# Group-norm statistics moved from the `side` PSUM bank to spare columns of `maxes`, with the head-1 score loads and x loads issued earlier and several per-unit steps reordered

A Trainium2 kernel in raw Bass, reviewed for correctness before it was run.

## The reference

~~~python
import numpy as np
import jax
import jax.numpy as jnp
def _softmax(x, axis=-1):
    return jax.nn.softmax(x, axis=axis)
def _gelu(x):
    return jax.nn.gelu(x, approximate=True)
def _silu(x):
    return jax.nn.silu(x)
def _sigmoid(x):
    return jax.nn.sigmoid(x)
def _layernorm(x, axis=-1, eps=1e-5):
    m = jnp.mean(x, axis=axis, keepdims=True)
    v = jnp.var(x, axis=axis, keepdims=True)
    return (x - m) / jnp.sqrt(v + eps)
def _scatter_add(tgt, idx, src, axis=0):
    return tgt.at[idx].add(src)
def _segment_sum(src, seg, n):
    return jax.ops.segment_sum(src, seg, n)
kernel_name = 'mk_conv_seq_d1_conv_nchw512_1da565'
def setup_inputs(seed: int = 0):
    np.random.seed(seed)
    _w = jnp.asarray
    def _rec_inputs():
        import jax
        import jax.numpy as jnp
        _gk = jax.random.key(seed)
        x = 7.22e-05 + 1 * jax.random.normal(jax.random.fold_in(_gk, 1), (16, 512, 32, 32), jnp.float32)
        return x
    x = _rec_inputs()
    def _L0_conv_setup():
        import jax, jax.numpy as jnp
        import numpy as np
        NUM_HEADS = 8
        NUM_GROUPS = 32
        EPS = 1e-05
        def group_norm(x, w, b):
            B, C, H, W = x.shape
            xg = x.reshape(B, NUM_GROUPS, -1)
            mean = xg.mean(axis=-1, keepdims=True)
            var = xg.var(axis=-1, keepdims=True)
            xg = (xg - mean) * jax.lax.rsqrt(var + EPS)
            return xg.reshape(B, C, H, W) * w[None, :, None, None] + b[None, :, None, None]
        key = jax.random.key(seed)
        ks = jax.random.split(key, 3)
        B, C, H, W = (16, 512, 32, 32)
        x = jax.random.normal(ks[0], (B, C, H, W), dtype=jnp.float32)
        norm_w = jnp.ones((C,), jnp.float32)
        norm_b = jnp.zeros((C,), jnp.float32)
        qkv_w = jax.random.normal(ks[1], (3 * C, C), dtype=jnp.float32) * C ** (-0.5)
        qkv_b = jnp.zeros((3 * C,), jnp.float32)
        proj_w = jax.random.normal(ks[2], (C, C), dtype=jnp.float32) * C ** (-0.5)
        proj_b = jnp.zeros((C,), jnp.float32)
        return {'x': x, 'norm_w': norm_w, 'norm_b': norm_b, 'qkv_w': qkv_w, 'qkv_b': qkv_b, 'proj_w': proj_w, 'proj_b': proj_b}
    _L0_conv_all = _L0_conv_setup()
    _L0_conv_in = {k: v for k, v in _L0_conv_all.items() if k in ('norm_w', 'norm_b', 'qkv_w', 'qkv_b', 'proj_w', 'proj_b', )}
    del _L0_conv_all
    return {
        "x": x,
        "L0_conv_norm_w": _L0_conv_in["norm_w"],
        "L0_conv_norm_b": _L0_conv_in["norm_b"],
        "L0_conv_qkv_w": _L0_conv_in["qkv_w"],
        "L0_conv_qkv_b": _L0_conv_in["qkv_b"],
        "L0_conv_proj_w": _L0_conv_in["proj_w"],
        "L0_conv_proj_b": _L0_conv_in["proj_b"],
    }
def reference(x, L0_conv_norm_w, L0_conv_norm_b, L0_conv_qkv_w, L0_conv_qkv_b, L0_conv_proj_w, L0_conv_proj_b):
    import jax
    import jax.numpy as jnp
    def _L0_conv_ref(x, norm_w, norm_b, qkv_w, qkv_b, proj_w, proj_b):
        import jax, jax.numpy as jnp
        import numpy as np
        NUM_HEADS = 8
        NUM_GROUPS = 32
        EPS = 1e-05
        def group_norm(x, w, b):
            B, C, H, W = x.shape
            xg = x.reshape(B, NUM_GROUPS, -1)
            mean = xg.mean(axis=-1, keepdims=True)
            var = xg.var(axis=-1, keepdims=True)
            xg = (xg - mean) * jax.lax.rsqrt(var + EPS)
            return xg.reshape(B, C, H, W) * w[None, :, None, None] + b[None, :, None, None]
        B, C, H, W = x.shape
        nh, hd = (NUM_HEADS, C // NUM_HEADS)
        L = H * W
        h = group_norm(x, norm_w, norm_b)
        qkv = jnp.einsum('oc,bcl->bol', qkv_w, h.reshape(B, C, L)) + qkv_b[None, :, None]
        qkv = qkv.reshape(B, 3, nh, hd, L)
        qkv = jnp.transpose(qkv, (1, 0, 2, 4, 3))
        q, k, v = (qkv[0], qkv[1], qkv[2])
        scale = hd ** (-0.5)
        attn = jax.nn.softmax(jnp.einsum('bnqd,bnkd->bnqk', q, k) * scale, axis=-1)
        h = jnp.einsum('bnqk,bnkd->bnqd', attn, v)
        h = jnp.transpose(h, (0, 1, 3, 2)).reshape(B, C, L)
        h = jnp.einsum('oc,bcl->bol', proj_w, h) + proj_b[None, :, None]
        return h.reshape(B, C, H, W) + x
    def _gn(v, G=32, eps=1e-5):
        B_, C_, H_, W_ = v.shape
        g = v.reshape(B_, G, C_ // G, H_, W_)
        m = jnp.mean(g, axis=(2, 3, 4), keepdims=True)
        s = jnp.var(g, axis=(2, 3, 4), keepdims=True)
        return ((g - m) / jnp.sqrt(s + eps)).reshape(v.shape)
    def _ln_c(v, eps=1e-6):
        m = jnp.mean(v, axis=1, keepdims=True)
        s = jnp.var(v, axis=1, keepdims=True)
        return (v - m) / jnp.sqrt(s + eps)
    def _ln_t(v, eps=1e-5):
        m = jnp.mean(v, axis=-1, keepdims=True)
        s = jnp.var(v, axis=-1, keepdims=True)
        return (v - m) / jnp.sqrt(s + eps)
    def _to_tokens(v):
        B_, C_, H_, W_ = v.shape
        return v.reshape(B_, C_, H_ * W_).transpose(0, 2, 1)
    def _from_tokens(t, like):
        B_, C_, H_, W_ = like.shape
        return t.transpose(0, 2, 1).reshape(B_, C_, H_, W_)
    x = _L0_conv_ref(x, L0_conv_norm_w, L0_conv_norm_b, L0_conv_qkv_w, L0_conv_qkv_b, L0_conv_proj_w, L0_conv_proj_b)
    return x
_drawn_inputs = setup_inputs
def setup_inputs(seed=0):
    import zlib
    import numpy as np
    out = dict(_drawn_inputs(seed))
    spreads = {'L0_conv_norm_w': (1.0, 0.2),
     'L0_conv_norm_b': (0.0, 0.1),
     'L0_conv_qkv_b': (0.0, 0.1),
     'L0_conv_proj_b': (0.0, 0.1)}
    factors = {}
    for name, (base, spread) in spreads.items():
        noise = np.random.default_rng([zlib.crc32(name.encode()), seed]).standard_normal(out[name].shape)
        drawn = base * np.exp(spread * noise) if base else spread * noise
        out[name] = jnp.asarray(drawn.astype(out[name].dtype))
    for name, factor in factors.items():
        out[name] = (out[name] * factor).astype(out[name].dtype)
    return out
~~~

## The kernel before

This version passed the check below.

Parts that the change does not touch are left out, as marked.

~~~python
from contextlib import ExitStack
import numpy as np
import concourse.bass as bass
from concourse import mybir
ALU = mybir.AluOpType
ACT = mybir.ActivationFunctionType
AX_X = mybir.AxisListType.X
F32 = mybir.dt.float32
F16 = mybir.dt.float16
P = 128
GROUPS = 32
EPS = 1e-5
TINY = 1e-30
P_SHIFT = 6.0 * float(np.log(2.0))
M_SCALE = 64.0
INV_SCALE = 4096.0
def ds(start, size):
    return bass.ds(start, size)
def build_attention_block(nc, x, norm_w, norm_b, qkv_w, qkv_b, proj_w, proj_b, ident_in, group_in, out):
    B, C, H, W = x.shape
    L = H * W
    HEADS = 8
    D = C // HEADS
    CT = C // P
    LT = L // P
    PAIRS = HEADS // 2
    T = B * PAIRS
    HALF = L // 2
    UNITS = LT
    ROWS = 3 * C + C
    RT = ROWS // P
    SCALE = float(D) ** -0.5
    assert D == 64 and HALF == 512 and CT == 4 and LT == 8 and PAIRS == CT
    Q0, Q1, K0, K1, V0, V1, O0, O1 = range(8)
    def side_uses(t):
        return 6 + 6 * t if isinstance(t, int) and t < PAIRS else 8 * t - 2
    EARLY_TILE = {3: 1, 4: 3, 5: 5, 6: 7}
    LATE_TILE = {2: 0, 3: 2, 4: 4, 5: 6}
    x_tiles = x.rearrange("b (t p) h w -> (b t) p (h w)", p=P)
    out_tiles = out.rearrange("b (t p) h w -> (b t) p (h w)", p=P)
    value_rows = nc.dram_tensor("value_rows", [2, C], F32, kind="Internal").ap()
    with ExitStack() as ctx:
        def sb(name, shape, dt=F32):
            return ctx.enter_context(nc.sbuf_tensor(name, shape, dt))
        def sem(name):
            return ctx.enter_context(nc.semaphore(name))
# ... lines 47 to 110 left out
        NORM_W, NORM_B, V_BIAS, V_SCALE = range(4)
        score = [ctx.enter_context(nc.psum_tensor(f"score{i}", [P, 2, HALF], F32)) for i in range(2)]
        maxes = ctx.enter_context(nc.psum_tensor("maxes", [P, L], F32))
        pv = ctx.enter_context(nc.psum_tensor("pv", [P, HALF], F32))
        side = ctx.enter_context(nc.psum_tensor("side", [P, HALF], F32))
# ... lines 116 to 197 left out
        LAST_USES = side_uses(T - 1) + 2
        @block.sync
        def _(sp):
# ... lines 201 to 208 left out
            sp.dma_start(ident[:], ident_in).then_inc(s_setup_in, 16)
            sp.dma_start(group_mean[:], group_in).then_inc(s_setup_in, 16)
            qkv_rows = qkv_w.rearrange("(t p) c -> p t c", p=P)
            sp.dma_start(row_homes[0].rearrange("p (t c) -> p t c", c=C), qkv_rows[:, 0:8, :]).then_inc(s_w_in, 16)
# ... lines 213 to 221 left out
            sp.dma_start(rows[:, V_BIAS, :], value_rows[1:2, :].to_broadcast([P, C])).then_inc(s_vscale_in, 16)
            def load_x(m):
                sp.dma_start(x_norm[:], x_tiles[ds(m, 1), :, :].rearrange("a p l -> p (a l)")).then_inc(s_xn, 16)
            for m in range(CT + 1):
                if m:
                    wait_passed(s_hlo, m)
                load_x(m)
            def load_scores(par):
                r = slice(D * par, D * par + D)
                sp.dma_start(q_a[par][0:D, :], qk[r, 0, 0, :]).then_inc(s_load_a[par], 16)
# ... lines 232 to 237 left out
                sp.dma_start(v_head[par][:], v_new[:, par, :, :]).then_inc(s_load_v[par], 16)
            def shift(g, par):
                r = slice(D * par, D * par + D)
                for qh in range(2):
                    wait_passed(s_oraw, 2 * g + qh + 1)
                    cols = slice(qh * HALF, (qh + 1) * HALF)
                    sp.dma_start(o_sum[r, cols], o_raw[qh][0:D, :]).then_inc(s_oshift[qh], 16)
                    sp.dma_start(o_part[r, cols], o_raw[qh][D:P, :]).then_inc(s_oshift[qh], 16)
            def load_residual(t):
                wait_passed(s_yx, 2 + 2 * (t - PAIRS))
                for qh in range(2):
                    sp.dma_start(x_res[qh][:], x_tiles[ds(t - PAIRS, 1), :, qh * HALF : (qh + 1) * HALF].rearrange("a p l -> p (a l)")).then_inc(s_res[qh], 16)
            def store(t):
                for qh in range(2):
                    wait_passed(s_yx, 2 + 2 * (t - PAIRS) + qh + 1)
                    sp.dma_start(out_tiles[ds(t - PAIRS, 1), :, qh * HALF : (qh + 1) * HALF].rearrange("a p l -> p (a l)"), y_tile[qh][:]).then_inc(s_out[qh], 16)
            wait_passed(s_qklo, 2 + 4)
            load_scores(0)
            wait_passed(s_vlo, 2)
            load_values(0)
            def pair(t, before, after, qkv, norm, proj):
                g = 2 * t
                if before:
                    wait_passed(s_exp, UNITS * g)
                load_scores(1)
                if before:
                    wait_passed(s_pfree, 4 + UNITS * g)
                load_values(1)
                if norm:
                    wait_passed(s_hlo, t + CT + 1)
                    load_x(t + CT + 1)
                if proj:
                    load_residual(t)
                if before:
                    shift(g - 1, 1)
                if after:
                    wait_passed(s_qklo, 2 + 4 * (t + 2))
                    wait_passed(s_exp, UNITS * (g + 1))
                    load_scores(0)
                wait_passed(s_olo, t + 1)
                wait_passed(s_ohi, t + 1)
                shift(g, 0)
                if after:
                    wait_passed(s_vlo, 2 * (t + 2))
                    wait_passed(s_pfree, 4 + UNITS * (g + 1))
                    load_values(0)
                if proj:
                    store(t)
            def flush():
                shift(HEADS * B - 1, 1)
                with sp.Fori(T, T + PAIRS) as t:
                    load_residual(t)
                    store(t)
            steps(sp, pair, flush)
            for i in range(2):
                sp.wait_ge(s_out[i], 16 + 16 * T)
        @block.tensor
        def _(pe):
            pe.wait_ge(s_setup_in, 16 * 6)
            for t in range(RT):
                pe.wait_ge(s_wrow, t + 1)
                if t >= 2:
                    pe.wait_ge(s_wlo, t - 1)
                for c in range(CT):
                    mm = pe.transpose(score[t % 2][:, 0, c * P : (c + 1) * P], w_row(t)[:, c * P : (c + 1) * P], ident[:])
                mm.then_inc(s_wt, 1)
            pe.wait_ge(s_wlo, RT)
            pe.wait_ge(s_consts, 1)
            def group_product(m):
                pe.wait_ge(s_stats, m + 1)
                pe.matmul(side[:, 0:1], group_mean[:], mean_var[:, 0:1], start=True, stop=True).then_inc(s_gmean, 1)
            def group_spread(m):
                pe.wait_ge(s_spread, m + 1)
                pe.matmul(side[:, 1:2], group_mean[:], spread[:], start=True, stop=True).then_inc(s_gvar, 1)
            for m in range(CT + 1):
                group_product(m)
                group_spread(m)
            pe.wait_ge(s_vareps, CT + 1)
            def half_of_products(w0, rhs_hi, rhs_lo, slot, qh, part):
                cols = slice(qh * HALF, (qh + 1) * HALF)
                for c in range(2 * part, 2 * part + 2):
                    r_hi, r_lo = (r[:, ds(slot + c, 1), cols].rearrange("p a l -> p (a l)") for r in (rhs_hi, rhs_lo))
                    pe.matmul(side[:], w_hi[:, c, ds(w0, P)], r_hi, start=(c == 0), stop=False)
                    pe.matmul(side[:], w_hi[:, c, ds(w0, P)], r_lo, start=False, stop=False)
                    mm = pe.matmul(side[:], w_lo[:, c, ds(w0, P)], r_hi, start=False, stop=(c == CT - 1))
                return mm
            def value_products(pair_of, slot, vh, part):
                for lt in range(4 * vh + 2 * part, 4 * vh + 2 * part + 2):
                    dst = side[:, (lt % 4) * P : (lt % 4 + 1) * P]
                    for c in range(CT):
                        hh, hl = (h[:, ds(slot + c, 1), lt * P : (lt + 1) * P].rearrange("p a l -> p (a l)") for h in (h_hi, h_lo))
                        wh, wl = (w[:, c, ds(2 * C + P * pair_of, P)] for w in (w_hi, w_lo))
# ... lines 330 to 333 left out
            def side_product(uses, target, group, part):
                if part == 0:
                    pe.wait_ge(s_side_free, uses + group + 1)
                slot = CT * ((target // CT) % 2) if isinstance(target, int) else CT * ((target >> 2) & 1)
                of = target % CT if isinstance(target, int) else target & 3
                if group in (V0, V1):
                    mm = value_products(of, slot, group - V0, part)
                elif group in (O0, O1):
                    mm = half_of_products(3 * C + P * of, o_hi, o_lo, slot, group - O0, part)
                else:
                    mm = half_of_products((C if group >= K0 else 0) + P * of, h_hi, h_lo, slot, group % 2, part)
                if part == 1:
                    mm.then_inc(s_side_full, 1)
            def max_tile(g, par, t):
                if t == 0:
                    pe.wait_ge(s_load_a[par], 64 * (g // 2 + 1) if isinstance(g, int) else 64 * (g >> 1) + 64)
                else:
                    pe.wait_ge(s_maxed, LT * g + t)
                for half in range(2):
                    mm = pe.matmul(maxes[:, half * HALF : (half + 1) * HALF], q_a[par][:, t * P : (t + 1) * P],
                                   k_a[par][:, half * HALF : (half + 1) * HALF], start=True, stop=True)
                mm.then_inc(s_max, 1)
            def max_rows(g, par):
# ... lines 357 to 359 left out
                mm.then_inc(s_mrow, 1)
            def scores(t, par, j):
                g = 2 * t + par
                qh, kp = divmod(j, 4)
                if j == 0:
                    pe.wait_ge(s_load_b[par], 32 * (t + 1))
                    pe.wait_ge(s_mrows, g + 1)
                pe.wait_ge(s_free[j % 2], UNITS // 2 * g + j // 2 + 1)
                cols = slice(qh * HALF, (qh + 1) * HALF)
                for i in range(2):
                    keys = slice((2 * kp + i) * P, (2 * kp + i + 1) * P)
                    pe.matmul(score[j % 2][:, i, :], k_a[par][:, keys], q_a[par][:, cols], start=True, stop=False)
                    mm = pe.matmul(score[j % 2][:, i, :], k_b[par][0 : D + 2, keys], q_b[par][0 : D + 2, cols], start=False, stop=True)
                mm.then_inc(s_full[j % 2], 1)
            def values(g, par, j):
                kp = j % 4
                if j == 0:
                    pe.wait_ge(s_load_v[par], 16 * (g // 2 + 1) if isinstance(g, int) else 16 * (g >> 1) + 16)
                if kp == 0 and not (isinstance(g, int) and g == 0 and j == 0):
                    pe.wait_ge(s_oraw, 2 * g + j // 4)
                pe.wait_ge(s_plo, 4 + UNITS * g + j + 1)
                for i in range(2):
                    v = v_head[par][:, 2 * kp + i, :]
# ... lines 383 to 385 left out
            def softmax_sums(g):
                pe.wait_ge(s_keylo, 2 + 2 * (g + 1))
                for t in range(LT):
                    for part in range(2):
                        mm = pe.matmul(maxes[:, 8 + t : 9 + t], key_parts[t // 4][:, part, (t % 4) * P : (t % 4 + 1) * P], ones[:],
                                       start=(part == 0), stop=(part == 1))
                mm.then_inc(s_z, 1)
            def inverse_rows(g):
                pe.wait_ge(s_invparts, g + 1)
                for t in range(LT):
                    for part in range(2):
                        mm = pe.matmul(maxes[:, t * P : (t + 1) * P], inv_parts[:, part, t : t + 1].to_broadcast([P, P]), ident16[:],
                                       start=(part == 0), stop=(part == 1))
                mm.then_inc(s_invrow, 1)
            pe.wait_ge(s_hlo, CT)
            for group in range(6):
                for part in range(2):
                    side_product(0, 0, group, part)
            pe.wait_ge(s_hlo, CT + 1)
            for t in range(LT):
                max_tile(0, 0, t)
            max_rows(0, 0)
            def pair(t, before, after, qkv, norm, proj):
                for par in range(2):
                    g = 2 * t + par
                    previous = before or par == 1
                    following = after or par == 0
                    for j in range(UNITS):
                        if j == 0:
                            if previous:
                                values(g - 1, 1 - par, UNITS - 2)
                            if norm and par == 1:
                                pe.wait_ge(s_side_free, side_uses(t) + V0 + 1)
                                group_product(t + CT + 1)
                            scores(t, par, j)
                        else:
                            scores(t, par, j)
                            if j >= 2:
                                values(g, par, j - 2)
                            elif previous:
                                values(g - 1, 1 - par, UNITS - 1)
                        if j == 2 and previous:
                            inverse_rows(g - 1)
                        if j == UNITS - 1 and following:
                            max_rows(g + 1, 1 - par)
                        group = (UNITS * par + j) // 2
                        if norm and group == V1 and j % 2 == 0:
                            pe.wait_ge(s_side_free, side_uses(t) + V1 + 1)
                            group_spread(t + CT + 1)
                        if following and j in EARLY_TILE:
                            max_tile(g + 1, 1 - par, EARLY_TILE[j])
                        if norm and group in (V0, V1) and j % 2 == 0:
                            if group == V0:
                                pe.wait_ge(s_dve, 3 * (t + CT + 1) + 1)
                            else:
                                pe.wait_ge(s_vareps, t + CT + 2)
                        if group in (Q0, V0) and j == 0 and qkv:
                            pe.wait_ge(s_hlo, CT * ((t + 1) >> 2) + CT)
                            pe.sem_inc(s_passed["pe"], 1)
                        if group < O0 and qkv:
                            side_product(side_uses(t), t + 1, group, j % 2)
                        if group >= O0 and proj:
                            if group == O0 and j % 2 == 0:
                                pe.wait_ge(s_olo, 1 + t)
                                pe.wait_ge(s_ohi, 1 + t)
                            side_projection(t, group, j % 2, qkv)
                        if following and j in LATE_TILE:
                            if LATE_TILE[j] == 0 and previous:
                                pe.wait_ge(s_denom, g)
                            max_tile(g + 1, 1 - par, LATE_TILE[j])
                        if j == 1 and previous:
                            softmax_sums(g - 1)
            def side_projection(t, group, part, after_qkv):
                uses = proj_uses(t, after_qkv) - O0
                side_product(uses, t - PAIRS, group, part)
            def flush():
                g = HEADS * B - 1
                for j in range(2):
                    values(g, 1, UNITS - 2 + j)
                softmax_sums(g)
                inverse_rows(g)
                pe.wait_ge(s_olo, 1 + T)
                pe.wait_ge(s_ohi, 1 + T)
                with pe.Fori(0, CT) as c:
                    for group in (O0, O1):
                        for part in range(2):
                            side_product(LAST_USES + 2 * c - O0, T - PAIRS + c, group, part)
            steps(pe, pair, flush)
        @block.scalar
        def _(act):
            for i in range(2):
                act.sem_inc(s_free[i], 1)
            act.sem_inc(s_side_free, 1)
            for t in range(RT):
                act.wait_ge(s_wt, t + 1)
                act.activation(w_hi[:, :, t * P : (t + 1) * P], score[t % 2][:, 0, :].rearrange("p (c r) -> p c r", c=CT),
                               ACT.Copy).then_inc(s_whi, 1)
            def slot_of(m):
                return ds(m % (2 * CT) if isinstance(m, int) else m & (2 * CT - 1), 1)
            def normed_high(m):
                act.wait_ge(s_xnorm, m + 1)
# ... lines 487 to 490 left out
            def side_out(uses, target, group):
                act.wait_ge(s_side_full, uses + group + 1)
                if group in (V0, V1):
                    vh = group - V0
                    if not (isinstance(target, int) and target == 0):
                        act.wait_ge(s_load_v[1], 16 * target)
                    act.activation(v_new[:, :, 4 * vh : 4 * vh + 4, 0:D], side[:].rearrange("p (t n d) -> p n t d", t=4, n=2),
                                   ACT.Copy).then_inc(s_vhi, 1)
                    return
                of = target % CT if isinstance(target, int) else target & 3
                column = ds((PAIRS if group >= K0 else 0) + of, 1)
                act.wait_ge(s_qklo, 4 * target + group + 1)
                act.sem_inc(s_passed["act"], 1)
                act.activation(qk_full[group % 2][:], side[:], ACT.Identity, bias=qk_bias[:, column],
                               scale=qk_scale[:, column]).then_inc(s_qkfull, 1)
                act.wait_ge(s_qkfull, 4 * target + group + 1)
# ... lines 507 to 512 left out
            def projected(uses, t, qh):
# ... lines 514 to 516 left out
                r = 3 * CT + (t % CT if isinstance(t, int) else t & 3)
                act.activation(y_tile[qh][:], side[:], ACT.Identity, bias=bias[:, ds(r, 1)], scale=row_scale[:, ds(r, 1)]).then_inc(s_y, 1)
                act.wait_ge(s_y, 2 * (t - PAIRS) + qh + 1)
                act.sem_inc(s_side_free, 1)
            def exponentials(t, par, j):
                g = 2 * t + par
                u = UNITS * g + j
                act.wait_ge(s_full[j % 2], UNITS // 2 * g + j // 2 + 1)
                act.wait_ge(s_plo, u + 1)
                act.wait_ge(s_keysum, u + 1)
                act.activation(prob[j % 4], score[j % 2][:], ACT.Exp, bias=exp_bias[:, 0:1], scale=SCALE).then_inc(s_exp, 1)
                act.wait_ge(s_exp, u + 1)
                act.sem_inc(s_free[j % 2], 1)
                act.wait_ge(s_pfree, u + 1)
# ... lines 531 to 535 left out
            def max_rows(g, par):
                act.wait_ge(s_mrow, g + 1)
                act.activation(q_b[par][D : D + 2, :], maxes[0:2, :], ACT.Copy).then_inc(s_mrows, 1)
            def output(g, qh):
                act.wait_ge(s_pfree, 4 + 4 * (2 * g + qh + 1))
                act.wait_ge(s_oshift[qh], 32 * g + 32)
                act.activation(o_raw[qh][:], pv[:], ACT.Copy).then_inc(s_oraw, 1)
            def denominators(g, par):
                act.wait_ge(s_invrow, g + 1)
                if par == 0:
                    act.wait_ge(s_omul, g // 2 + 1 if isinstance(g, int) else (g >> 1) + 1)
                r = slice(D * par, D * par + D)
                act.activation(denom[r, :], maxes[r, :], ACT.Copy, scale=1.0 / INV_SCALE).then_inc(s_denom, 1)
            def output_high(q):
                act.wait_ge(s_omul, 1 + q + 1)
# ... lines 551 to 554 left out
            max_rows(0, 0)
            def pair(t, before, after, qkv, norm, proj):
                for par in range(2):
                    g = 2 * t + par
# ... lines 559 to 595 left out
        def _(dve):
# ... lines 597 to 613 left out
            def fold(t, bias_row, scale_row):
                link(dve.tensor_tensor_reduce(denom[:, 0:C], w_row(t), rows[:, bias_row, :], 1.0, 0.0,
                                              ALU.mult, ALU.add, bias_w[:, t : t + 1]))
                link(dve.tensor_tensor(w_row(t), w_row(t), rows[:, scale_row, :], ALU.mult))
                link(dve.tensor_reduce(row_max[:, t : t + 1], w_row(t), AX_X, ALU.max, apply_absolute_value=True))
            def scale_rows(t0, t1, with_bias):
                r = slice(t0, t1)
                link(dve.tensor_tensor(bias[:, r], bias_w[:, r], bias_in[:, r], ALU.add))
                if with_bias:
                    link(dve.tensor_scalar(bias_abs[:, r], bias[:, r], -1.0, None, ALU.mult))
                    link(dve.tensor_tensor(bias_abs[:, r], bias_abs[:, r], bias[:, r], ALU.max))
                    link(dve.tensor_tensor(row_max[:, r], row_max[:, r], bias_abs[:, r], ALU.max))
                link(dve.tensor_scalar(row_scale[:, r], row_max[:, r], TINY, None, ALU.max))
                link(dve.reciprocal(row_inv[:, r], row_scale[:, r]))
            def low_rows(t):
# ... lines 629 to 631 left out
            def split_rows(t0, t1):
                for t in range(t0, t1):
                    dve.tensor_scalar(w_row(t), w_row(t), row_inv[:, t : t + 1], None, ALU.mult).then_inc(s_wrow, 1)
                    if t > t0:
                        low_rows(t - 1)
                low_rows(t1 - 1)
            for t in range(3 * CT):
                fold(t, NORM_B, NORM_W)
            scale_rows(0, 2 * CT, True)
            scale_rows(2 * CT, 3 * CT, False)
            dve.sem_inc(s_vscale, 1)
            link(dve.tensor_tensor(qk_scale[:, 0:PAIRS], row_scale[:, 0:PAIRS], row_scale[:, PAIRS : 2 * PAIRS], ALU.mult))
            link(dve.memset(qk_scale[:, PAIRS:], 1.0))
            link(dve.tensor_tensor(qk_bias[:, 0:PAIRS], bias[:, 0:PAIRS], row_scale[:, PAIRS : 2 * PAIRS], ALU.mult))
            link(dve.tensor_tensor(qk_bias[:, PAIRS:], bias[:, PAIRS : 2 * PAIRS], row_inv[:, PAIRS : 2 * PAIRS], ALU.mult))
            split_rows(0, 3 * CT)
            dve.wait_ge(s_vscale_in, 32)
            for t in range(3 * CT, RT):
                fold(t, V_BIAS, V_SCALE)
            scale_rows(3 * CT, RT, False)
            split_rows(3 * CT, RT)
            def statistics(m):
                dve.wait_ge(s_xn, 16 * (m + 1))
                for half in range(2):
                    dve.bn_stats(stats[:, half, :], x_norm[:, half * HALF : (half + 1) * HALF]).then_inc(s_bn, 1)
                dve.wait_ge(s_bn, 2 * (m + 1))
                dve.sem_inc(s_passed["dve"], 1)
                dve.bn_aggr(mean_var[:], stats[:].rearrange("p a s -> p (a s)")).then_inc(s_stats, 1)
            def spreads(m):
                dve.wait_ge(s_gmean, m + 1)
                dve.tensor_copy(g_mean[:], side[:, 0:1]).then_inc(s_dve, 1)
                dve.wait_ge(s_dve, 3 * m + 1)
                dve.tensor_tensor(dev[:], mean_var[:, 0:1], g_mean[:], ALU.subtract).then_inc(s_dve, 1)
                dve.wait_ge(s_dve, 3 * m + 2)
                dve.tensor_tensor(dev2[:], dev[:], dev[:], ALU.mult).then_inc(s_dve, 1)
                dve.wait_ge(s_dve, 3 * m + 3)
                dve.tensor_tensor(spread[:], dev2[:], mean_var[:, 1:2], ALU.add).then_inc(s_spread, 1)
            def variance(m):
                dve.wait_ge(s_gvar, m + 1)
                dve.tensor_scalar(var_eps[:], side[:, 1:2], EPS, None, ALU.add).then_inc(s_vareps, 1)
            def normalise(m):
                dve.wait_ge(s_rstd, m + 1)
                dve.tensor_scalar(x_norm[:], x_norm[:], g_mean[:], rstd[:], ALU.subtract, ALU.mult).then_inc(s_xnorm, 1)
            for m in range(CT + 1):
                statistics(m)
                spreads(m)
                variance(m)
                normalise(m)
            def side_low(target, group):
                if group in (V0, V1):
                    vh = group - V0
                    new = v_new[:, :, 4 * vh : 4 * vh + 4, :]
                    dve.wait_ge(s_vhi, 2 * target + vh + 1)
                    dve.tensor_tensor(new[:, :, :, D : 2 * D], side[:].rearrange("p (t n d) -> p n t d", t=4, n=2),
                                      new[:, :, :, 0:D], ALU.subtract).then_inc(s_vlo, 1)
                    dve.wait_ge(s_vlo, 2 * target + vh + 1)
                    dve.sem_inc(s_side_free, 1)
                    return
                cols = slice((group % 2) * HALF, (group % 2 + 1) * HALF)
# ... lines 691 to 696 left out
            def add_residual(t, qh):
                dve.wait_ge(s_y, 2 * (t - PAIRS) + qh + 1)
                dve.wait_ge(s_res[qh], 16 * (t - PAIRS) + 16)
                dve.tensor_tensor(y_tile[qh][:], y_tile[qh][:], x_res[qh][:], ALU.add).then_inc(s_yx, 1)
            def reduce_max(g, par, t):
                dve.wait_ge(s_max, LT * g + t + 1)
                dve.tensor_reduce(neg_max[par][:, t : t + 1], maxes[:], AX_X, ALU.max, negate=True).then_inc(s_maxed, 1)
                if t == LT - 1:
                    dve.wait_ge(s_maxed, LT * (g + 1))
                    dve.tensor_scalar(neg_max_scaled[:], neg_max[par][:], 1.0 / M_SCALE, None, ALU.mult).then_inc(s_mscaled, 1)
                    dve.wait_ge(s_mscaled, g + 1)
                    dve.tensor_copy(neg_max_parts[par][:, :, 0], neg_max_scaled[:]).then_inc(s_mhi, 1)
# ... lines 709 to 718 left out
            def inverses(g):
                dve.wait_ge(s_z, 1 + g + 1)
                dve.reciprocal(inv[:], maxes[:, 8 : 8 + LT]).then_inc(s_inv, 1)
                dve.wait_ge(s_inv, g + 1)
                dve.tensor_scalar(inv_scaled[:], inv[:], INV_SCALE, None, ALU.mult).then_inc(s_inv_scaled, 1)
                dve.wait_ge(s_inv_scaled, g + 1)
                dve.tensor_copy(inv_parts[:, 0, :], inv_scaled[:]).then_inc(s_invhi, 1)
                dve.wait_ge(s_invhi, g + 1)
                dve.tensor_tensor(inv_parts[:, 1, :], inv_scaled[:], inv_parts[:, 0, :], ALU.subtract).then_inc(s_invparts, 1)
            for group in range(6):
                side_low(0, group)
            for t in range(LT):
                reduce_max(0, 0, t)
            def pair(t, before, after, qkv, norm, proj):
                for par in range(2):
                    g = 2 * t + par
                    previous = before or par == 1
                    following = after or par == 0
                    for j in range(UNITS):
                        if norm and par == 1 and j == 0:
                            spreads(t + CT + 1)
                        if norm and par == 1 and j == 2:
                            variance(t + CT + 1)
                        if following and j in EARLY_TILE:
                            reduce_max(g + 1, 1 - par, EARLY_TILE[j])
                        low_probabilities(UNITS * g + j, j)
                        if j == 0 and previous:
                            key_low(g - 1, 1)
                        if j == 1 and previous:
                            inverses(g - 1)
                        if j == 4:
                            key_low(g, 0)
                        if following and j in LATE_TILE:
                            reduce_max(g + 1, 1 - par, LATE_TILE[j])
                        group = (UNITS * par + j) // 2
                        if j % 2 == 1:
                            if group < O0 and qkv:
                                side_low(t + 1, group)
                            if group >= O0 and proj:
                                add_residual(t, group - O0)
                        if norm and par == 0 and j == 2:
                            statistics(t + CT + 1)
                        if norm and par == 1 and j == 3:
                            normalise(t + CT + 1)
            def flush():
                key_low(HEADS * B - 1, 1)
                inverses(HEADS * B - 1)
                with dve.Fori(T, T + PAIRS) as t:
                    for qh in range(2):
                        add_residual(t, qh)
            steps(dve, pair, flush)
        @block.gpsimd
        def _(pool):
            pool.sem_inc(s_pfree, 4)
            pool.sem_inc(s_z, 1)
            pool.sem_inc(s_keysum, 4)
            for i in range(2):
                pool.sem_inc(s_oshift[i], 32)
                pool.sem_inc(s_out[i], 16)
# ... lines 778 to 780 left out
            def slot_of(m):
                return ds(m % (2 * CT) if isinstance(m, int) else m & (2 * CT - 1), 1)
            def inverse_spread(m):
                pool.wait_ge(s_vareps, m + 1)
                pool.tensor_tensor(rstd[:], var_eps[:], minus_half[:], ALU.pow).then_inc(s_rstd, 1)
            def normed_low(m):
                pool.wait_ge(s_hhi, m + 1)
                hi, lo = (h[:, slot_of(m), :].rearrange("p a l -> p (a l)") for h in (h_hi, h_lo))
                pool.tensor_tensor(lo, x_norm[:], hi, ALU.subtract).then_inc(s_hlo, 1)
            pool.wait_ge(s_setup_v, 3)
            for m in range(CT + 1):
                inverse_spread(m)
                normed_low(m)
            ADDS = 7
            def add_keys(g, par, j):
                i, kp = divmod(j, 4)
                w = 2 * g + i
                acc, pr = key_sums[i], prob[j % 4]
                pool.wait_ge(s_exp, UNITS * g + j + 1)
                if kp == 0:
                    pool.wait_ge(s_keylo, 2 * g + i + 1)
                    pool.tensor_tensor(acc[:], pr[:, 0, :], pr[:, 1, :], ALU.add).then_inc(s_pool, 1)
                    pool.wait_ge(s_pool, ADDS * w + 1)
                else:
                    for k in range(2):
                        pool.tensor_tensor(acc[:], acc[:], pr[:, k, :], ALU.add).then_inc(s_pool, 1)
                        pool.wait_ge(s_pool, ADDS * w + 2 * kp + k)
                pool.sem_inc(s_keysum, 1)
                if kp == 3:
                    pool.sem_inc(s_acc, 1)
            def merge(q):
                for qh in range(2):
                    pool.wait_ge(s_oshift[qh], 32 + 64 * (q + 1))
                pool.tensor_tensor(o_sum, o_sum, o_part, ALU.add).then_inc(s_oadd, 1)
            def divide(q):
                pool.wait_ge(s_oadd, q + 1)
                pool.wait_ge(s_denom, 2 * (q + 1))
                pool.tensor_tensor(o_sum, o_sum, denom[:], ALU.mult).then_inc(s_omul, 1)
            def output_low(q):
                pool.wait_ge(s_ohi, 1 + q + 1)
                hi, lo = (o[:, slot_of(q), :].rearrange("p a l -> p (a l)") for o in (o_hi, o_lo))
                pool.tensor_tensor(lo, o_sum, hi, ALU.subtract).then_inc(s_olo, 1)
            def pair(t, before, after, qkv, norm, proj):
                for par in range(2):
                    g = 2 * t + par
                    for j in range(UNITS):
                        add_keys(g, par, j)
                        if par == 0 and before:
                            if j == 3:
                                merge(t - 1)
                            if j == 4:
                                divide(t - 1)
                            if j == 6:
                                output_low(t - 1)
                        if par == 1 and norm:
                            if j == 2:
                                inverse_spread(t + CT + 1)
                            if j == 5:
                                normed_low(t + CT + 1)
            def flush():
                merge(T - 1)
                divide(T - 1)
                output_low(T - 1)
            steps(pool, pair, flush)
_INS = ["x", "L0_conv_norm_w", "L0_conv_norm_b", "L0_conv_qkv_w", "L0_conv_qkv_b", "L0_conv_proj_w", "L0_conv_proj_b"]
def kernel(**inputs):
    import numpy as _np
    import concourse.bacc as _bacc
    from concourse import mybir as _mybir
    from concourse.bass_utils import run_bass_kernel_spmd as _run
    nc = _bacc.Bacc("TRN2", target_bir_lowering=False, num_devices=1)
    arrays, args = {}, []
    channels_per_group = inputs["x"].shape[1] // GROUPS
    constants = {
# ... lines 855 to 857 left out
    for name in _INS + list(constants):
        a = _np.ascontiguousarray(inputs[name] if name in inputs else constants[name])
        arrays[f"in_{name}"] = a
        args.append(nc.dram_tensor(f"in_{name}", a.shape, _mybir.dt.from_np(a.dtype), kind="ExternalInput").ap())
    y = nc.dram_tensor("out_y", inputs["x"].shape, _mybir.dt.float32, kind="ExternalOutput").ap()
# ... lines 863 to 866 left out
~~~

## The change

The group-norm matmuls for the next activation tile no longer queue for `side`, which carries the QKV and projection products. They use columns 16 and 17 of `maxes` in the gap between the row-max hand-off and the softmax sums, which removes several tensor-engine waits on the side bank. The odd head's scores are loaded at the end of the preceding pair, and the next x tile is fetched first in each pair. The statistics, variance and inverse-spread steps therefore run one unit earlier, and the late row-max reduction runs ahead of `key_low`.

~~~diff
--- before.py
+++ after.py
@@ -252,21 +252,19 @@
                     wait_passed(s_yx, 2 + 2 * (t - PAIRS) + qh + 1)
                     sp.dma_start(out_tiles[ds(t - PAIRS, 1), :, qh * HALF : (qh + 1) * HALF].rearrange("a p l -> p (a l)"), y_tile[qh][:]).then_inc(s_out[qh], 16)
             wait_passed(s_qklo, 2 + 4)
             load_scores(0)
+            load_scores(1)
             wait_passed(s_vlo, 2)
             load_values(0)
             def pair(t, before, after, qkv, norm, proj):
                 g = 2 * t
-                if before:
-                    wait_passed(s_exp, UNITS * g)
-                load_scores(1)
+                if norm:
+                    wait_passed(s_hlo, t + CT + 1)
+                    load_x(t + CT + 1)
                 if before:
                     wait_passed(s_pfree, 4 + UNITS * g)
                 load_values(1)
-                if norm:
-                    wait_passed(s_hlo, t + CT + 1)
-                    load_x(t + CT + 1)
                 if proj:
                     load_residual(t)
                 if before:
                     shift(g - 1, 1)
@@ -280,8 +278,10 @@
                 if after:
                     wait_passed(s_vlo, 2 * (t + 2))
                     wait_passed(s_pfree, 4 + UNITS * (g + 1))
                     load_values(0)
+                    wait_passed(s_exp, UNITS * (g + 2))
+                    load_scores(1)
                 if proj:
                     store(t)
             def flush():
                 shift(HEADS * B - 1, 1)
@@ -304,12 +304,12 @@
             pe.wait_ge(s_wlo, RT)
             pe.wait_ge(s_consts, 1)
             def group_product(m):
                 pe.wait_ge(s_stats, m + 1)
-                pe.matmul(side[:, 0:1], group_mean[:], mean_var[:, 0:1], start=True, stop=True).then_inc(s_gmean, 1)
+                pe.matmul(maxes[:, 16:17], group_mean[:], mean_var[:, 0:1], start=True, stop=True).then_inc(s_gmean, 1)
             def group_spread(m):
                 pe.wait_ge(s_spread, m + 1)
-                pe.matmul(side[:, 1:2], group_mean[:], spread[:], start=True, stop=True).then_inc(s_gvar, 1)
+                pe.matmul(maxes[:, 17:18], group_mean[:], spread[:], start=True, stop=True).then_inc(s_gvar, 1)
             for m in range(CT + 1):
                 group_product(m)
                 group_spread(m)
             pe.wait_ge(s_vareps, CT + 1)
@@ -413,13 +413,14 @@
                     for j in range(UNITS):
                         if j == 0:
                             if previous:
                                 values(g - 1, 1 - par, UNITS - 2)
+                            scores(t, par, j)
                             if norm and par == 1:
-                                pe.wait_ge(s_side_free, side_uses(t) + V0 + 1)
                                 group_product(t + CT + 1)
-                            scores(t, par, j)
                         else:
+                            if norm and par == 1 and j == 1:
+                                group_spread(t + CT + 1)
                             scores(t, par, j)
                             if j >= 2:
                                 values(g, par, j - 2)
                             elif previous:
@@ -428,18 +429,10 @@
                             inverse_rows(g - 1)
                         if j == UNITS - 1 and following:
                             max_rows(g + 1, 1 - par)
                         group = (UNITS * par + j) // 2
-                        if norm and group == V1 and j % 2 == 0:
-                            pe.wait_ge(s_side_free, side_uses(t) + V1 + 1)
-                            group_spread(t + CT + 1)
                         if following and j in EARLY_TILE:
                             max_tile(g + 1, 1 - par, EARLY_TILE[j])
-                        if norm and group in (V0, V1) and j % 2 == 0:
-                            if group == V0:
-                                pe.wait_ge(s_dve, 3 * (t + CT + 1) + 1)
-                            else:
-                                pe.wait_ge(s_vareps, t + CT + 2)
                         if group in (Q0, V0) and j == 0 and qkv:
                             pe.wait_ge(s_hlo, CT * ((t + 1) >> 2) + CT)
                             pe.sem_inc(s_passed["pe"], 1)
                         if group < O0 and qkv:
@@ -453,8 +446,10 @@
                             if LATE_TILE[j] == 0 and previous:
                                 pe.wait_ge(s_denom, g)
                             max_tile(g + 1, 1 - par, LATE_TILE[j])
                         if j == 1 and previous:
+                            if norm and par == 1:
+                                pe.wait_ge(s_vareps, t + CT + 2)
                             softmax_sums(g - 1)
             def side_projection(t, group, part, after_qkv):
                 uses = proj_uses(t, after_qkv) - O0
                 side_product(uses, t - PAIRS, group, part)
@@ -658,18 +653,18 @@
                 dve.sem_inc(s_passed["dve"], 1)
                 dve.bn_aggr(mean_var[:], stats[:].rearrange("p a s -> p (a s)")).then_inc(s_stats, 1)
             def spreads(m):
                 dve.wait_ge(s_gmean, m + 1)
-                dve.tensor_copy(g_mean[:], side[:, 0:1]).then_inc(s_dve, 1)
+                dve.tensor_copy(g_mean[:], maxes[:, 16:17]).then_inc(s_dve, 1)
                 dve.wait_ge(s_dve, 3 * m + 1)
                 dve.tensor_tensor(dev[:], mean_var[:, 0:1], g_mean[:], ALU.subtract).then_inc(s_dve, 1)
                 dve.wait_ge(s_dve, 3 * m + 2)
                 dve.tensor_tensor(dev2[:], dev[:], dev[:], ALU.mult).then_inc(s_dve, 1)
                 dve.wait_ge(s_dve, 3 * m + 3)
                 dve.tensor_tensor(spread[:], dev2[:], mean_var[:, 1:2], ALU.add).then_inc(s_spread, 1)
             def variance(m):
                 dve.wait_ge(s_gvar, m + 1)
-                dve.tensor_scalar(var_eps[:], side[:, 1:2], EPS, None, ALU.add).then_inc(s_vareps, 1)
+                dve.tensor_scalar(var_eps[:], maxes[:, 17:18], EPS, None, ALU.add).then_inc(s_vareps, 1)
             def normalise(m):
                 dve.wait_ge(s_rstd, m + 1)
                 dve.tensor_scalar(x_norm[:], x_norm[:], g_mean[:], rstd[:], ALU.subtract, ALU.mult).then_inc(s_xnorm, 1)
             for m in range(CT + 1):
@@ -736,28 +731,28 @@
                     following = after or par == 0
                     for j in range(UNITS):
                         if norm and par == 1 and j == 0:
                             spreads(t + CT + 1)
-                        if norm and par == 1 and j == 2:
+                        if norm and par == 1 and j == 1:
                             variance(t + CT + 1)
                         if following and j in EARLY_TILE:
                             reduce_max(g + 1, 1 - par, EARLY_TILE[j])
                         low_probabilities(UNITS * g + j, j)
                         if j == 0 and previous:
                             key_low(g - 1, 1)
                         if j == 1 and previous:
                             inverses(g - 1)
+                        if following and j in LATE_TILE:
+                            reduce_max(g + 1, 1 - par, LATE_TILE[j])
                         if j == 4:
                             key_low(g, 0)
-                        if following and j in LATE_TILE:
-                            reduce_max(g + 1, 1 - par, LATE_TILE[j])
                         group = (UNITS * par + j) // 2
                         if j % 2 == 1:
                             if group < O0 and qkv:
                                 side_low(t + 1, group)
                             if group >= O0 and proj:
                                 add_residual(t, group - O0)
-                        if norm and par == 0 and j == 2:
+                        if norm and par == 0 and j == 1:
                             statistics(t + CT + 1)
                         if norm and par == 1 and j == 3:
                             normalise(t + CT + 1)
             def flush():
@@ -832,9 +827,9 @@
                                 divide(t - 1)
                             if j == 6:
                                 output_low(t - 1)
                         if par == 1 and norm:
-                            if j == 2:
+                            if j == 1:
                                 inverse_spread(t + CT + 1)
                             if j == 5:
                                 normed_low(t + CT + 1)
             def flush():
~~~

## The check

The check is the build for the chip, then a run in the instruction-level simulator with its race detector on. The run must end, and the outputs must be finite and agree with the reference within bounds. The ways it can end:

A. it passes
B. a data race: two accesses to the same memory (SBUF, PSUM or DRAM) that nothing orders, a PSUM bank conflict among them
C. a semaphore race: a wait that different increments can meet, or an increment or clear that is not ordered with a wait and can change what the wait sees
D. deadlock or hang: instructions wait on each other for ever, whether the build finds the cycle, the simulator stops, or the run times out
E. NaN or inf turns up in an output or on the way
F. wrong values: finite, but they differ from the reference by more than the check allows
G. a read of memory that was never written or still holds another tile's data, or an access out of bounds
H. the build refuses the kernel: no space, an operand or instruction that the hardware rules do not allow, or a check of the builder such as low-precision accumulation
I. the chip stops the program with an error

## The review, before the run

**`maxes` columns 16 and 17 (most risk).** This bank is shared by max tiles, max rows, softmax sums and inverse rows.

- Before `group_product` (par 1, j=0), the last user is ACT's `max_rows(g)`, which reads `maxes[0:2, :]`. The product now follows `scores(t, par, j)`, whose j=0 branch holds `pe.wait_ge(s_mrows, g + 1)`, so that read is over.
- The DVE reductions of head g precede that row copy. `denominators` up to head g-2 were covered by `pe.wait_ge(s_denom, g)` at j=2 of the preceding head.
- DVE copies column 16 and then waits `s_dve` 3m+1. The `s_spread` increment comes later, and PE waits for it before `group_spread`, so PE does not write the bank during the copy.
- `variance` reads column 17 and raises `s_vareps` to m+1. With m = t+CT+1, the wait `pe.wait_ge(s_vareps, t + CT + 2)` before `softmax_sums` is exact.
- Between j=0 and that wait PE writes, besides the product and the spread, only score, pv and side. The tile tables start at j=2 and `inverse_rows` is at j=2.
- In the prelude, `s_stats` of tile m+1 follows `variance(m)` on DVE. `pe.wait_ge(s_vareps, CT + 1)` still precedes the first max tile.
- Both matmuls open and close their own group over 128 partitions, and no other group in `maxes` is open then, so no open accumulation is cleared and no unwritten element is read.

**`side`.** Nothing but products uses it now. `side_product` part 0 keeps its own `s_side_free` wait, so the removed waits protected only the old columns.

**Deadlock, par 1 with norm (least trusted).**

- PE runs scores 0, product, V0 part 0, spread, scores 1, V0 part 1, then the `s_vareps` wait.
- DVE runs `spreads`, low probabilities 0, `key_low(g-1, 1)`, then `variance`.
- `spreads` needs only `s_gmean` and DVE's completed par-0 work, including `side_low` of K1. The old PE code waited for K1's release before scores 0 of par 1, so ACT cannot have placed K1's evacuation after that exponential.
- Low probabilities 0 need scores 0, which PE has already issued. `key_low(g-1, 1)` was already required by `softmax_sums` through `s_keylo`.
- GpSimd waits for `s_vareps` after `add_keys` of unit 1. That needs scores 1, which PE issues after the spread. No cycle closes.

**DVE `statistics` at par 0, j=1.** It waits for `load_x(t+CT+1)`. SP reaches that load after `s_exp` 16t, `store(t-1)` and `s_hlo` t+CT+1. All three come from pair t-1, so DVE does not wait on its own later work.

**`reduce_max` before `key_low` at j=4.** Tile 4 needs tile 3's reduction, done earlier in the same unit, and a side bank released at j=3. It does not need `key_low(g, 0)`.

**Score loads for head 1.** There is one prelude load plus T-1 in `if after`, which makes T.

- The wait `UNITS * (g + 2)` in pair t equals the old `UNITS * g` in pair t+1, so `q_a[1]` and `k_a[1]` are overwritten at the same safe point.
- The source `qk` is complete, since SP has already passed `s_qklo` 2+4(t+2). The prelude load follows `s_qklo` 6, which covers all four Q/K groups.
- The ACT-side guard on overwriting `qk` is in omitted lines. Its load now arrives no later than before. PE passes its 64(t+1) wait before the next increments, so another load cannot satisfy that wait.

**`store(t)` behind the `s_exp` wait.** The last exponential of pair t can depend on `store(t-1)` through `projected`, but never on `store(t)`.

**`x_norm`.** `wait_passed(s_hlo, t + CT + 1)` still guards the load. `load_values(1)` now follows that wait, which is met in the preceding pair.

**`rstd`, `var_eps`, `mean_var`, `spread`.** Each rewrite still follows its last reader through `s_rstd`, `s_gmean`, `s_gvar` or, for `rstd`, `s_vareps`.

**Numerics and build.** The matmuls keep their fp32 operands and outputs. Each output is one column inside one PSUM bank. No semaphore or buffer is added.

Chances: A 0.86, B 0.05, C 0.02, D 0.04, E 0.005, F 0.01, G 0.005, H 0.005, I 0.005.

Forecast: A

## The result

The version passed the check.

## Which parts matter

Each of these was run through the same check:

- the change without its part at lines 256 to 262 (from `wait_passed(s_vlo, 2)`) of the kernel before: deadlocked ("DeadlockException: Deadlock detected! / simulate(): machine quiescent with 42 timeline(s) still parked — deadlock: /   core 0 I-1003: parked on DeviceAcquire { device: Engine { engine: PE, component: WAIT_STAGE }, role: OTHER, parts: DeviceParts { mask: 65535, mode: 0 } }")
- the change without its part at lines 308 to 441 (from `pe.matmul(side[:, 0:1], group_mean[:], mean_var[:, 0:1], start=True, s`) of the kernel before: read memory that it had not written, or went out of bounds ("RuntimeError: Attempt to read data for psum tensor maxes (id: 3) accessed memory that's uninitialized")
- the change without its part at lines 457 to 662 (from `softmax_sums(g - 1)`) of the kernel before: read memory that it had not written, or went out of bounds ("RuntimeError: Attempt to read data for psum tensor side (id: 5) accessed memory that's uninitialized")

## Why

The version passed with the race detector on, so the detector reported no unordered access in that run. The explanation below is read from the code. The left-out runs test only part of it.

**Columns 16 and 17 of `maxes`.** On odd heads the tensor engine must not write this tensor while ScalarE's `max_rows` copies `maxes[0:2, :]`. The old order put `group_product` ahead of `scores(t, par, j)`, which was harmless while it wrote `side`. The new order puts it after, so it inherits the wait in the j == 0 branch of `scores`, `pe.wait_ge(s_mrows, g + 1)`. Had the product stayed in front of `scores`, it could have overwritten element 16 of both row-max rows, or met ScalarE in one bank (not run).

**From the product to the softmax sums.** `spreads` copies column 16 and waits for that copy before it raises `s_spread`. PE waits for `s_spread` before `group_spread` writes column 17. `variance` reads column 17 and raises `s_vareps` to m + 1 = t + CT + 2, which is exactly the value in `pe.wait_ge(s_vareps, t + CT + 2)` before `softmax_sums(g - 1)`. Between `group_spread` and that wait, the printed PE code writes only `score`, `pv` and `side`. Without the wait, PE could write columns 8 to 15 while VectorE read column 17 of the same bank (not run alone).

**Producer and consumer move together.** Two runs show this.
- Without lines 308 to 441, PE still writes `side` and VectorE reads `maxes`. The simulator refused the read of "psum tensor maxes (id: 3)".
- Without lines 457 to 662, `dve.tensor_copy` reads `side[:, 0:1]` again, and the read of "psum tensor side (id: 5)" was refused.

The prelude runs the statistics before any max tile or side product, so the wrong tensor has never been written there. The second run also drops the new `s_vareps` wait. It stopped at the uninitialised read, so it says nothing about that wait.

**The removed side waits.** `pe.wait_ge(s_side_free, side_uses(t) + V0 + 1)` has the value that `side_product` itself awaits at part 0, `uses + group + 1`. The V1 wait matches in the same way. The products keep their guard.

**Deadlock on odd heads.** PE issues scores 0, then the product, then V0 part 0, then the spread, then scores 1 and V0 part 1, then waits for `s_vareps`. V0 part 0 waits for K1's release of `side`, which the old code awaited still earlier, before scores 0. Ahead of `variance`, VectorE needs `s_gmean`, the unit-0 probabilities and `key_low(g - 1, 1)`. Scores 0 are already issued. GpSimd's `inverse_spread` stands after `add_keys` of unit 1, and scores 1 are issued before PE's `s_vareps` wait.

**Loads.** Head 1 gets one prelude load and one in each `if after`. After the end of pair t that is t + 2 loads, matching the 64 * (g // 2 + 1) = 64(t + 2) that head 2t + 3 awaits. `wait_passed(s_exp, UNITS * (g + 2))` in pair t equals the old `UNITS * g` of pair t + 1.

The run without lines 256 to 262 deadlocked with PE parked. By that line range, the later `load_x` stays deleted and the early one is missing, so the pairs issue no `load_x` at all. `statistics(t + CT + 1)` stands at the end of unit j == 1 on VectorE, and its `s_xn` wait cannot be met. The next head's reductions stand after it, and PE's `max_tile` calls wait for those. The message does not name the PE wait. The same run also has two head-1 loads in every pair with `after`, so it does not test the new load position by itself.

The evidence does not settle the guards in the left-out lines, whether any of the reorderings is faster, or whether each wait is needed.

## On a chip

The passing run used the simulator's ordering, so a chip run would still have to confirm the numbers, and no speed was shown. By the Trainium skill's PSUM page, two engines in one bank and quadrant at once raise an error instead of stalling, even on disjoint columns. Safety on the chip therefore rests on semaphore waits such as `s_mrows`, `s_spread` and `s_vareps`, read in the code.

## The review in hindsight

The forecast of A was right. The deciding step was the walk over every user of `maxes`: "The product now follows `scores(t, par, j)`, whose j=0 branch holds `pe.wait_ge(s_mrows, g + 1)`", joined to the exact value of the `s_vareps` wait before `softmax_sums`. It also argued from the printed code that no cycle closes on odd heads by placing scores 0 and scores 1 ahead of the waits that depend on them, and it counted the head-1 loads as one plus T-1.

One small slip did no harm. The review calls `maxes` "This bank", but [P, L] in fp32 with L = 1024 is 4 KiB per partition, which is two banks. Columns 8 to 17 all lie in the first, so the conclusions stand.

## What to carry to other kernels

When a small result moves into spare columns of a PSUM tensor, list every engine that touches that bank just before and just after, and find the wait that closes each side. Disjoint columns are no protection, because the PSUM page counts collisions by bank and quadrant. Move producer and consumer together: two runs here with only one of them moved ended in an uninitialised read. When a DMA load changes place in a queue, count the loads per trip against the consumer's wait.
